# A change to a kernel

A Trainium2 kernel in raw Bass. Each change is traced through the code before it is run; then its result is given, and at the end why.

## The inputs

The reference program's inputs, by name, type and shape:

~~~text
L0_attn_x: float32 [16, 512, 128]
L0_attn_Wq: float32 [128, 128]
L0_attn_bq: float32 [128]
L0_attn_Wk: float32 [128, 128]
L0_attn_bk: float32 [128]
L0_attn_Wv: float32 [128, 128]
L0_attn_bv: float32 [128]
L0_attn_Wo: float32 [128, 128]
L0_attn_bo: float32 [128]
L0_attn_relative_k: float32 [255, 8]
L0_attn_relative_v: float32 [255, 8]
L0_ffn_router_w: float32 [128, 8]
L0_ffn_router_b: float32 [8]
L0_ffn_w1: float32 [8, 128, 256]
L0_ffn_b1: float32 [8, 256]
L0_ffn_w2: float32 [8, 256, 128]
L0_ffn_b2: float32 [8, 128]
L0_ffn_sw1: float32 [2, 128, 256]
L0_ffn_sb1: float32 [2, 256]
L0_ffn_sw2: float32 [2, 256, 128]
L0_ffn_sb2: float32 [2, 128]
~~~

## The kernel

This version passes the check below. Parts that the changes do not touch are left out, as marked.

~~~python
import math
from contextlib import ExitStack
import numpy as np
import concourse.bass as bass
from concourse import mybir
F32 = mybir.dt.float32
F16 = mybir.dt.float16
U32 = mybir.dt.uint32
U8 = mybir.dt.uint8
ALU = mybir.AluOpType
ACT = mybir.ActivationFunctionType
AX_X = mybir.AxisListType.X
P = 128
B, L, D = 16, 512, 128
H, DK = 16, 8
MAX_LEN = 128
NE, NS, HID = 8, 2, 256
EXPERTS = NS + NE
LN_EPS = 1e-5
SCALE = float(np.float32(1.0) / np.sqrt(DK).astype(np.float32))
PAIRS = B // 2
TOK = 2 * L
QT = 4
QUADS = 8
ROWS = QT * QUADS
STEPS = L // ROWS
# ... lines 27 to 29 left out
RK_COLS = 2 * L - QT
RV_COLS = (L - ROWS) + L
# ... lines 32 to 42 left out
FAR_COLS = (RT - FAR) * P
KEYS = L + FAR_COLS
START = 1
W_SCALE = 64.0
# ... lines 47 to 50 left out
IDENT = 36
# ... lines 52 to 55 left out
CHUNKS = 2 * EXPERTS
IN_PAIR = 5
def chunk_in(pair, s, first_step):
    n = pair * IN_PAIR + s - first_step
    return n if first_step <= s < first_step + IN_PAIR and n < CHUNKS else None
OWN = {(0, 1): "values0", (1, 0): "values1"}
FIRST_LOADS = {1: (0, 0), 2: (0, 1), 3: (0, 2), 11: (1, 0), 12: (1, 1), 13: (1, 2)}
# ... lines 63 to 69 left out
def attention_ffn(nc, x, w_qkv, cols, rows, wo_t, bo, rk_win, rv_win, rw, rb, w1, w2, b2,
                  sw1, sw2, sb2, b1_cols, consts, rel_scratch, out):
    with ExitStack() as ctx:
        def sb(name, shape, dt=F32):
            return ctx.enter_context(nc.sbuf_tensor(name, shape, dt))
        def sem(name):
            return ctx.enter_context(nc.semaphore(name))
# ... lines 77 to 81 left out
        m4, iota8, ident = const[:, M4:M4 + 4], const[:, IOTA:IOTA + NE], const[:, IDENT:IDENT + P]
# ... lines 83 to 85 left out
        w_qkv_s = sb("w_qkv_s", [P, 3, D])
        wq_s, wk_s, wv_s = (w_qkv_s[:, i, :] for i in range(3))
        wo_s = sb("wo_s", [P, D])
        cols_s, rows_s = sb("cols_s", [P, 3]), sb("rows_s", [P, 3, D])
# ... lines 90 to 92 left out
        bo_row = sb("bo_row", [P, D])
        rk_split = sb("rk_split", [REL_K, RK_COLS], F16)
        rw_s = sb("rw_s", [P, NE])
        rw_split = sb("rw_split", [P, 2, NE], F16)
        rb_row = sb("rb_row", [P, NE])
        w1_h, w1_l = (sb(n, [P, EXPERTS, HID], F16) for n in ("w1_h", "w1_l"))
        w2_h, w2_l = (sb(n, [P, EXPERTS, 2, D], F16) for n in ("w2_h", "w2_l"))
        b1_s = sb("b1_s", [P, EXPERTS, 2])
        b2_s = sb("b2_s", [EXPERTS, D])
        half_pow = sb("half_pow", [P, 8])
        e_const = sb("e_const", [P, TPB])
        settled, settled_rows = sb("settled", [P, 1]), sb("settled_rows", [P, 4])
        stats = sb("stats", [P, 8, 6])
        mv = sb("mv", [P, 8, 2])
# ... lines 107 to 113 stand in the diff
        keys = [sb(f"keys{i}", [P, 8 * KEYS], F16) for i in range(2)]
        k_both = [a[:, 0:4 * KEYS].rearrange("p (h b c) -> p h b c", h=2, b=2) for a in keys]
        k_hi = [a[:, 4 * KEYS:6 * KEYS].rearrange("p (b c) -> p b c", b=2) for a in keys]
        k_swap = [a[:, 6 * KEYS:8 * KEYS].rearrange("p (b c) -> p b c", b=2) for a in keys]
        v_s = sb("v_s", [P, 8, D])
        v_far = sb("v_far", [P, 2, RT - FAR, D])
# ... lines 120 to 125 stand in the diff
        rv_step = sb("rv_step", [P, RT, ROWS * DK])
        neg_max = sb("neg_max", [P, QUADS])
        row_sum = [sb(f"row_sum{i}", [P, STEPS * QUADS]) for i in range(2)]
        inv_all = sb("inv_all", [P, 2, PAIRS * STEPS * QUADS], F16)
        head_rows, head_scaled = sb("head_rows", [P, 2, H]), sb("head_scaled", [P, 2, H])
        probs = sb("probs", [P, QUADS, L])
        probs_t = [sb(f"probs_t{i}", [P, QUADS, RT, P]) for i in range(2)]
        w1_s = attn_t[:, 3 * TOK:3 * TOK + EXPERTS * HID].rearrange("p (e h) -> p e h", e=EXPERTS)
        w2_s = attn_t[:, 3 * TOK + EXPERTS * HID:3 * TOK + 2 * EXPERTS * HID].rearrange("p (e k d) -> p e k d", e=EXPERTS, k=2)
        rk3 = probs[0:REL_K, 5:7, :].rearrange("p a c -> p (a c)")[:, 0:RK_COLS]
        v_masked = sb("v_masked", [P, 2 * ROWS, 4])
# ... lines 137 to 143 stand in the diff
        x1 = q_f[:, 0:TPB * D].rearrange("p (t d) -> p t d", d=D)
        free = keys[0][:].bitcast(F32)
        acc = free[:, 0:8 * D].rearrange("p (s t d) -> p s t d", s=2, t=TPB)
        h_t = free[:, 8 * D:8 * D + 2 * L].rearrange("p (s c) -> p s c", s=2)
# ... lines 148 to 157 left out
        chosen = sb("chosen", [P, TPB, EXPERTS])
        pick = sb("pick", [P, TPB, 2, NE])
        neg_mean, shift = sb("neg_mean", [P, TPB]), sb("shift", [P, TPB])
        comb = sb("comb", [P, 2, TPB, EXPERTS])
        comb_split = sb("comb_split", [P, TPB, 3, 32], F16)
        comb_t = sb("comb_t", [3 * 32, L], F16)
        b2_split = sb("b2_split", [3 * 32, D], F16)
        split = keys[0][:, 8 * L:12 * L].rearrange("p (a s c) -> p a s c", a=2, s=2)
        h_hi, h_lo = split[:, 0], split[:, 1]
# ... lines 167 to 174 stand in the diff
        first_q_landed, first_k_landed, rk_high = sem("first_q_landed"), sem("first_k_landed"), sem("rk_high")
        x_batch_landed = sem("x_batch_landed")
        var_ready, rstd_ready, xn_ready, xn_tr = sem("var_ready"), sem("rstd_ready"), sem("xn_ready"), sem("xn_tr")
        xn_t_ready, proj_done, hi_ready = sem("xn_t_ready"), sem("proj_done"), sem("hi_ready")
        q_ready, k_ready, nat_ready = sem("q_ready"), sem("k_ready"), sem("nat_ready")
        nat_tr, q_split_low, v_ready = sem("nat_tr"), sem("q_split_low"), sem("v_ready")
        dve_link, ln_link, inv_link = sem("dve_link"), sem("ln_link"), sem("inv_link")
        k_low_ready, q_low_ready, v_far_ready = sem("k_low_ready"), sem("q_low_ready"), sem("v_far_ready")
        q_split_ready, q_rel_tr = sem("q_split_ready"), sem("q_rel_tr")
        q_rel_ready = sem("q_rel_ready")
        stat_ready, rv_landed = sem("stat_ready"), sem("rv_landed")
        score_done, max_done, exp_done, inv_done = sem("score_done"), sem("max_done"), sem("exp_done"), sem("inv_done")
        tr_done, evac_act, evac_dve = sem("tr_done"), sem("evac_act"), sem("evac_dve")
        av_done, rel_reduced, step_link = sem("av_done"), sem("rel_reduced"), sem("step_link")
        rel_tr, rel_t_ready = sem("rel_tr"), sem("rel_t_ready")
        rel_stored = (sem("rel_stored_even"), sem("rel_stored_odd"))
        rel_landed, rel_nat_tr, o_ready, wo_done = sem("rel_landed"), sem("rel_nat_tr"), sem("o_ready"), sem("wo_done")
        inv_t_done, pool_link = sem("inv_t_done"), sem("pool_link")
        spread_ready = sem("spread_ready")
        ffn_link, x1_var, x1_rstd = sem("ffn_link"), sem("x1_var"), sem("x1_rstd")
        hn_ready, hn_tr, h_ready = sem("hn_ready"), sem("hn_tr"), sem("h_ready")
        h_low, hid_high, hid_low = sem("h_low"), sem("hid_high"), sem("hid_low")
        gate_done, gap_ready, comb_ready = sem("gate_done"), sem("gap_ready"), sem("comb_ready")
        comb_tr, comb_t_ready, bias_done, bias_added = sem("comb_tr"), sem("comb_t_ready"), sem("bias_done"), sem("bias_added")
# ... lines 199 to 211 stand in the diff
        counted = (bias_added, h_low, hid_high, inv_link, q_copies_landed, k_copies_landed, x_batch_landed, av_done, bias_done, comb_ready, comb_t_ready, comb_tr,
                   evac_act, evac_dve, exp_done, ffn_link, final_ready, gap_ready, gate_done,
# ... lines 214 to 216 left out
                   stat_ready, step_link, stored, tr_done, up_done, pool_link, spread_ready, inv_t_done,
                   wo_done, x1_rstd, x1_var, y_used)
        counted_back = (down_done, hid_low)
# ... lines 220 to 231 stand in the diff
            sp.dma_start(x_pair[:], x_rows[0, :, :, :]).then_inc(x_landed, 16)
            load(const[:], consts)
            load(w_qkv_s[:], w_qkv)
            load(cols_s[:], cols)
# ... lines 236 to 241 left out
                sp.sem_inc(semaphore, START)
            for semaphore in counted_back:
# ... lines 244 to 255 stand in the diff
                    for dst, src in ((bo_row, bo), (rb_row, rb)):
                        load_ffn(dst[:], src.partition_broadcast(P))
                    load_ffn(b1_s[:], b1_cols)
                    load_ffn(b2_s[0:NS, :], sb2)
                    load_ffn(b2_s[NS:, :], b2)
            def value_window(pair, s):
                blocks = rv_win[:, ROWS * DK * s:ROWS * DK * s + RT * P * DK].rearrange("p (t c) -> p t c", t=RT)
                sp.wait_ge(av_done, START + pair * STEPS + s)
                sp.dma_start(rv_step[:], blocks[:, :, 0:ROWS * DK]).then_inc(rv_landed, 16)
            def store_rel(pair, row, s):
                sp.wait_ge(rel_t_ready, START + pair * STEPS + s + 1)
                for half in range(2):
                    cols = slice((2 * s + half) * P, (2 * s + half + 1) * P)
                    sp.dma_start(rel_scratch[bass.ds(row, 32), cols], rel_t[32 * half:32 * half + 32, s % 2, :]).then_inc(rel_stored[s % 2], 16)
            def first_queries(cols, landed):
                def part(rows):
                    return rows.rearrange("p (b c) -> p b c", b=2)[:, :, cols]
                sp.wait_ge(hi_ready, START + 2)
                for half in range(2):
# ... lines 275 to 290 stand in the diff
                for half in range(2):
# ... lines 292 to 301 stand in the diff
                    for piece, source in enumerate((k_hi[parity], k_lo)):
                        sp.dma_start(k_both[parity][64 * piece:64 * piece + 64, half, b, :], source[64 * half:64 * half + 64, b, :]).then_inc(k_copies_landed, 16)
                    sp.dma_start(k_swap[parity][64 - 64 * half:128 - 64 * half, b, :], k_hi[parity][64 * half:64 * half + 64, b, :]).then_inc(k_copies_landed, 16)
            def pair_windows(pair, parity, first, ahead):
                row = sp.snap(sp.to_reg(pair * 32))
# ... lines 307 to 310 left out
                for s in range(STEPS):
# ... lines 312 to 315 left out
                    if s >= 3:
                        store_rel(pair, row, s - 3)
# ... lines 318 to 325 left out
                    if not ahead and s in FIRST_LOADS:
                        b, part = FIRST_LOADS[s]
                        if part == 0:
                            if b == 0:
                                sp.wait_ge(q_split_low, START + PAIRS * 2)
# ... lines 331 to 343 left out
            rel_rows = rel_scratch.rearrange("(b h) (t p d) -> b t p h d", h=H, p=P, d=DK)
# ... lines 345 to 358 left out
            def load_next(b):
                sp.wait_ge(rel_nat_tr, START + b)
# ... lines 361 to 371 stand in the diff
                pair_windows(2 * i + 2, 0, False, True)
            pair_windows(PAIRS - 1, 1, False, False)
            value_window(PAIRS - 1, STEPS - 1)
            row_last = sp.snap(sp.to_reg((PAIRS - 1) * 32))
            for s in range(STEPS - 3, STEPS):
                store_rel(PAIRS - 1, row_last, s)
            for half in rel_stored:
                sp.wait_ge(half, START + PAIRS * STEPS * 16)
# ... lines 380 to 387 left out
        def _(pool):
# ... lines 389 to 391 left out
            nc.gpsimd.memset(comb[:], 1.0 / NS / W_SCALE).then_inc(setup_pool, 1)
            nc.gpsimd.memset(chosen[:], 1.0 / NS).then_inc(setup_pool, 1)
# ... lines 394 to 396 left out
            nc.gpsimd.memset(per_scale[:], 1.0 / W_SCALE).then_inc(setup_pool, 1)
            nc.gpsimd.memset(comb_split[:], 0.0).then_inc(setup_pool, 1)
            nc.gpsimd.memset(b2_split[:], 0.0).then_inc(setup_pool, 1)
# ... lines 400 to 403 left out
            def normalised(pair):
                pool.wait_ge(rstd_ready, START + pair + 1)
                for t in range(8):
# ... lines 407 to 412 stand in the diff
            def split_low(pair, b):
                pool.wait_ge(q_split_ready, START + pair * 2 + b + 1)
                natural = q_nat[:, b, :].rearrange("p (l h d) -> p h l d", l=QT, d=DK)
                nc.gpsimd.tensor_tensor(q_split[:, b, :, 2, :, :], natural, q_split[:, b, :, 0, :, :], ALU.subtract).then_inc(q_split_low, 1)
            def far_values(pair, b):
                pool.wait_ge(v_ready, START + pair * 2 + b + 1)
                nc.gpsimd.tensor_tensor(v_far[:, b, :, :], v_s[:, b * RT + FAR:b * RT + RT, :],
                                        rv_last_row[:].unsqueeze(1).broadcast_to([P, RT - FAR, D]), ALU.add).then_inc(v_far_ready, 1)
            def spread_high(s):
                rows = q_twice[:].rearrange("p a (b c) -> p (a b) c", b=2)[:, :, s * ROWS:(s + 1) * ROWS]
                nc.gpsimd.tensor_tensor(stat_hi[s % 2][:].rearrange("p a b q (l h) -> p (a b) (q l) h", h=DK),
                                        rows.unsqueeze(3).broadcast_to([P, 4, ROWS, DK]),
                                        mask8h[:].unsqueeze(1).unsqueeze(1).broadcast_to([P, 4, ROWS, DK]), ALU.mult).then_inc(stat_ready, 1)
            def spread_low(s):
                for odd in range(2):
                    rows = q_lo_pair[:, odd, :].rearrange("p (b q o l) -> p b o q l", b=2, o=2, l=QT)[:, :, odd, s * DUOS:(s + 1) * DUOS, :]
                    out = stat_lo[s % 2][:].rearrange("p b (q o) (l h) -> p b o q l h", o=2, h=DK)[:, :, odd, :, :, :]
                    for b in range(2):
                        last = nc.gpsimd.tensor_tensor(out[:, b, :, :, :], rows[:, b, :, :].unsqueeze(3).broadcast_to([P, DUOS, QT, DK]),
                                                       mask8h[:].unsqueeze(1).unsqueeze(1).broadcast_to([P, DUOS, QT, DK]), ALU.mult)
                    last.then_inc(stat_ready, 1)
            def spread_relative(s):
                quads = q_rel[:, s * QUADS:(s + 1) * QUADS, :, :].rearrange("k q g h -> k (q g) h")
                nc.gpsimd.tensor_tensor(
                    stat_rel[s % 2][:].rearrange("k q g l h -> k (q g) l h"),
                    quads.unsqueeze(2).broadcast_to([REL_K, QUADS * 4, QT, DK]),
                    mask4h[0:REL_K].unsqueeze(1).broadcast_to([REL_K, QUADS * 4, QT, DK]), ALU.mult).then_inc(stat_ready, 1)
            def deviations_after(b):
                pool.wait_ge(x1_var, START + b + 1)
                nc.gpsimd.tensor_tensor(var_eps[:, 0:TPB], mv[:, 0:TPB, 1], eps[:], ALU.add).then_inc(pool_link, 1)
                nc.gpsimd.tensor_tensor(neg_mean[:], mv[:, 0:TPB, 0], minus_one[:], ALU.mult).then_inc(pool_link, 1)
# ... lines 444 to 446 left out
                nc.gpsimd.tensor_tensor(shift[:], neg_mean[:], rstd[:, 0:TPB], ALU.mult).then_inc(x1_rstd, 1)
            def gate_exponentials(b):
                pool.wait_ge(gap_ready, START + b * 2 + 2)
                nc.gpsimd.tensor_tensor(e_pair[:, :, 1], e_const[:], gap[:], ALU.pow).then_inc(pool_link, 1)
                pool.wait_ge(pool_link, START + b * POOL_LINKS + 4)
# ... lines 452 to 457 stand in the diff
                else:
                    pool.wait_ge(q_copies_landed, START + (pair + 1) * COPIES * 16)
                for s in range(STEPS):
                    if first and s == GROUP_STEPS:
                        pool.wait_ge(q_copies_landed, START + COPIES * 16)
# ... lines 463 to 472 left out
                            pool.wait_ge(q_rel_ready, START + pair * 4 + 4)
                        spread_relative(s)
# ... lines 475 to 480 stand in the diff
                    if ahead and s == 14:
                        split_low(pair + 1, 0)
# ... lines 483 to 495 left out
            for i in range(PAIRS // 2 - 1):
                pair_steps(2 * i + 1, False, True)
                pair_steps(2 * i + 2, False, True)
            pair_steps(PAIRS - 1, False, False)
            def gate_weights(b, slot):
                pool.wait_ge(pool_link, START + b * POOL_LINKS + 6)
                nc.gpsimd.tensor_tensor(prob2[:], e_pair[:], e_sum[:].unsqueeze(2).broadcast_to([P, TPB, 2]), ALU.mult).then_inc(pool_link, 1)
                pool.wait_ge(pool_link, START + b * POOL_LINKS + 7)
                nc.gpsimd.tensor_tensor(pick[:], pick[:], prob2[:].unsqueeze(3).broadcast_to([P, TPB, 2, NE]), ALU.mult).then_inc(pool_link, 1)
                pool.wait_ge(pool_link, START + b * POOL_LINKS + 8)
                nc.gpsimd.tensor_tensor(chosen[:, :, NS:], pick[:, :, 0, :], pick[:, :, 1, :], ALU.add).then_inc(pool_link, 1)
# ... lines 507 to 509 left out
                nc.gpsimd.tensor_copy(comb_split[:, :, 0:3:2, 0:EXPERTS], chosen[:].unsqueeze(2).broadcast_to([P, TPB, 2, EXPERTS])).then_inc(pool_link, 1)
                pool.wait_ge(pool_link, START + b * POOL_LINKS + 10)
                nc.gpsimd.tensor_tensor(comb_split[:, :, 1, 0:EXPERTS], chosen[:], comb_split[:, :, 0, 0:EXPERTS],
                                        ALU.subtract).then_inc(comb_ready, 1)
# ... lines 514 to 533 left out
        def _(act):
            def rows_t(pair, half, bank):
                act.wait_ge(xn_tr, START + pair * 2 + half + 1)
                nc.scalar.activation(xn_t[:, half * L:(half + 1) * L], ps[:, bank, :], ACT.Copy).then_inc(xn_t_ready, 1)
            def plain_keys(pair, b, bank):
                act.wait_ge(proj_done, START + pair * 6 + b + 1)
                nc.scalar.activation(q_f[:, b * L:(b + 1) * L], ps[:, bank, :], ACT.Copy).then_inc(k_ready, 1)
            def high_keys(pair, parity, b):
                act.wait_ge(k_ready, START + pair * 2 + b + 1)
                plain = q_f[:, b * L:(b + 1) * L]
                nc.scalar.activation(k_hi[parity][:, b, FAR_COLS:KEYS], plain, ACT.Identity, bias=bks_col[:, 0:1])
                nc.scalar.activation(k_hi[parity][:, b, 0:FAR_COLS], plain[:, FAR * P:L], ACT.Identity, bias=bk_far_col[:, 0:1]).then_inc(hi_ready, 1)
            def natural_queries(pair, b, bank):
                act.wait_ge(nat_tr, START + pair * 2 + b + 1)
                nc.scalar.activation(q_nat[:, b, :], ps[:, bank, :], ACT.Copy).then_inc(nat_ready, 1)
            def queries(pair, b, bank):
                act.wait_ge(k_low_ready, START + pair * 2 + b + 1)
                act.wait_ge(proj_done, START + pair * 6 + 2 + b + 1)
                nc.scalar.activation(q_f[:, b * L:(b + 1) * L], ps[:, bank, :], ACT.Identity, bias=bq_col[:, 0:1]).then_inc(q_ready, 1)
            def high_queries(pair, b):
                act.wait_ge(q_ready, START + pair * 2 + b + 1)
                nc.scalar.activation(q_hi[:, b * L:(b + 1) * L], q_f[:, b * L:(b + 1) * L], ACT.Copy).then_inc(hi_ready, 1)
            def first_high_queries(b):
                act.wait_ge(q_ready, START + b + 1)
                nc.scalar.activation(q_hi[:, b * L:(b + 1) * L], q_f[:, b * L:(b + 1) * L], ACT.Copy).then_inc(hi_ready, 1)
            def first_high_keys(b, bank):
                act.wait_ge(proj_done, START + 2 + b + 1)
# ... lines 561 to 569 stand in the diff
                act.wait_ge(q_rel_tr, START + pair * 4 + b * 2 + half + 1)
                nc.scalar.activation(q_rel[:, :, b * 2 + half, :], bank_h(bank, 8 * P)[0:REL_K, :].rearrange("k (h q) -> k q h", h=DK),
                                     ACT.Copy).then_inc(q_rel_ready, 1)
            def evacuate(pair, s, j):
                for q in (IN_ROUND * j + 2, IN_ROUND * j + 3):
                    act.wait_ge(tr_done, START + pair * TILES + s * QUADS + q + 1)
                    nc.scalar.activation(probs_t[s % 2][:, q, :, :].rearrange("p r c -> p (r c)"), ps[:, tr_bank(q), :], ACT.Copy).then_inc(evac_act, 1)
# ... lines 577 to 584 left out
            def normalised(b, slot):
                act.wait_ge(x1_rstd, START + b + 1)
                for t in range(TPB):
                    last = nc.scalar.activation(x1[:, t, :], acc[:, slot, t, :], ACT.Identity, bias=shift[:, t:t + 1], scale=rstd[:, t:t + 1])
                last.then_inc(hn_ready, 1)
            def first_h(bank):
                act.wait_ge(hn_tr, START + 1)
                nc.scalar.activation(h_t[:, 0, :], ps[:, bank, :], ACT.Copy).then_inc(h_ready, 1)
                nc.scalar.activation(h_hi[:, 0, :], ps[:, bank, :], ACT.Copy).then_inc(h_ready, 1)
            def score_round(pair, parity, s, j, first, ahead):
# ... lines 595 to 612 left out
                if j == 1:
                    evacuate(pair, s, 0)
                elif s:
# ... lines 616 to 622 stand in the diff
                    high_keys(pair + 1, 1 - parity, j)
                if ahead and j == 1 and s in (12, 13):
                    high_queries(pair + 1, s - 12)
# ... lines 626 to 634 left out
            def prepare_h(b, slot):
                act.wait_ge(hn_tr, START + b + 1)
                nc.scalar.activation(h_t[:, slot, :], ps[:, 0, :], ACT.Copy).then_inc(h_ready, 1)
                nc.scalar.activation(h_hi[:, slot, :], ps[:, 0, :], ACT.Copy).then_inc(h_ready, 1)
            def hidden(b, slot, e):
                n = slot * EXPERTS + e
                act.wait_ge(hid_low, SLOTS + b * EXPERTS + e - SLOTS + 1)
                for k in range(2):
                    act.wait_ge(up_done, START + b * 20 + e * 2 + k + 1)
                    nc.scalar.activation(hid[:, n % SLOTS, k, :], ps[:, up_bank(e, k), :], ACT.Gelu, bias=b1_s[:, e, k:k + 1],
                                         scale=1.0 / W_SCALE).then_inc(gelu_done, 1)
                act.wait_ge(down_done, SLOTS + b * EXPERTS + e - SLOTS + 1)
                act.wait_ge(gelu_done, START + b * 20 + e * 2 + 2)
                nc.scalar.activation(hid_h[:, n % SLOTS, :, :], hid[:, n % SLOTS, :, :], ACT.Copy).then_inc(hid_high, 1)
            def batch(b, slot, ahead):
                for e in range(EXPERTS):
# ... lines 651 to 657 left out
            def prepare_weights(b):
                act.wait_ge(comb_tr, START + b + 1)
                nc.scalar.activation(comb_t[:], bank_h(0, L)[0:3 * 32, :], ACT.Copy).then_inc(comb_t_ready, 1)
            act.wait_ge(loaded, 16 * LOADS)
            nc.scalar.activation(rk_split[:], rk3, ACT.Copy).then_inc(rk_high, 1)
# ... lines 663 to 665 left out
            for b in range(2):
                first_high_queries(b)
# ... lines 668 to 673 stand in the diff
            pair_steps(0, 0, True, True)
            for i in range(PAIRS // 2 - 1):
                pair_steps(2 * i + 1, 1, False, True)
                pair_steps(2 * i + 2, 0, False, True)
            pair_steps(PAIRS - 1, 1, False, False)
            last_step(PAIRS - 1)
            act.wait_ge(ffn_loaded, 16 * FFN_LOADS)
# ... lines 681 to 686 left out
        def _(dve):
# ... lines 688 to 712 left out
            def low_keys(pair, parity, b):
                dve.wait_ge(hi_ready, START + pair * 4 + b + 1)
                plain = q_f[:, b * L:(b + 1) * L]
                nc.vector.scalar_tensor_tensor(k_lo[:, b, FAR_COLS:KEYS], plain, bks_col[:, 0:1], k_hi[parity][:, b, FAR_COLS:KEYS], ALU.add, ALU.subtract)
                nc.vector.scalar_tensor_tensor(k_lo[:, b, 0:FAR_COLS], plain[:, FAR * P:L], bk_far_col[:, 0:1], k_hi[parity][:, b, 0:FAR_COLS],
                                               ALU.add, ALU.subtract).then_inc(k_low_ready, 1)
            def first_normalised():
                dve.wait_ge(rstd_ready, START + 1)
                for t in range(8):
                    nc.vector.tensor_scalar(x_pair[:, t, :], x_pair[:, t, :], mv[:, t, 0:1], rstd[:, t:t + 1],
                                            ALU.subtract, ALU.mult).then_inc(xn_ready, 1)
# ... lines 724 to 726 left out
            def first_low_queries(b):
                dve.wait_ge(hi_ready, START + b + 1)
                cols = slice(b * L, (b + 1) * L)
                nc.vector.tensor_tensor(q_lo[:, cols], q_f[:, cols], q_hi[:, cols], ALU.subtract).then_inc(q_low_ready, 1)
            def first_low_keys(b, bank):
                dve.wait_ge(hi_ready, START + 2 + b + 1)
# ... lines 733 to 745 stand in the diff
                nc.vector.tensor_copy(q_split[:, b, :, 0, :, :], natural).then_inc(dve_link, 1)
                dve.wait_ge(dve_link, START + pair * 2 + b + 1)
                nc.vector.tensor_copy(q_split[:, b, :, 1, :, :], q_split[:, b, :, 0, :, :]).then_inc(q_split_ready, 1)
            def first_relative_queries(b, bank):
                dve.wait_ge(q_rel_tr, START + b * 2 + 2)
                nc.vector.tensor_copy(q_rel[:, :, b * 2 + 1, :],
                                      bank_h(bank, 8 * P)[0:REL_K, :].rearrange("k (h q) -> k q h", h=DK)).then_inc(q_rel_ready, 1)
            def values(pair, b, bank):
                dve.wait_ge(proj_done, START + pair * 6 + 5 + b)
                nc.vector.tensor_tensor(v_s[:, b * 4:b * 4 + 4, :], ps[:, bank, :].rearrange("p (t c) -> p t c", t=RT),
                                        bv_row[:].unsqueeze(1).broadcast_to([P, RT, D]), ALU.add).then_inc(v_ready, 1)
# ... lines 757 to 765 left out
            def mask_products(pair, s):
                dve.wait_ge(av_done, START + pair * STEPS + s + 1)
                nc.vector.tensor_tensor(v_masked[:], ps[:, AV_BANK, 0:256].rearrange("p (c h) -> p c h", h=4),
                                        m4.unsqueeze(1).broadcast_to([P, 2 * ROWS, 4]), ALU.mult).then_inc(step_link, 1)
                nc.vector.tensor_tensor(r_masked[:], ps[:, AV_BANK, 256:512].rearrange("p (g l h) -> p g l h", l=QT, h=DK),
                                        m4.unsqueeze(1).unsqueeze(3).broadcast_to([P, 8, QT, DK]), ALU.mult).then_inc(step_link, 1)
# ... lines 772 to 785 left out
            def score_round(pair, parity, s, j, first, ahead):
# ... lines 787 to 818 left out
                else:
                    if products:
                        rel_out(*trailing)
                    evacuate(pair, s, 0)
# ... lines 823 to 834 stand in the diff
                        first_statistics()
                    if (s, j) == (9, 1):
# ... lines 837 to 862 left out
            def choice_picks(b, link):
                link.wait()
                link(nc.vector.tensor_copy(top_f[:], top_i[:, :, 0:2]))
                nc.vector.tensor_tensor(gap[:], top8[:, :, 1], top8[:, :, 0], ALU.subtract).then_inc(gap_ready, 1)
# ... lines 867 to 875 left out
            def first_division(bank):
                dve.wait_ge(ffn_link, START + 1)
                dve.wait_ge(inv_t_done, START + 1)
                nc.vector.tensor_tensor(by_query(o_sum_t), ps[:, bank, :].rearrange("p (l c) -> p l c", l=QT), by_query(o_sum_t), ALU.mult).then_inc(o_ready, 1)
# ... lines 880 to 883 left out
            def first_rows():
                dve.wait_ge(ffn_link, START + 2)
                nc.vector.tensor_tensor(acc[:, 0, :, :], x1, bo_row[:].unsqueeze(1).broadcast_to([P, TPB, D]), ALU.add).then_inc(ffn_link, 1)
# ... lines 887 to 897 left out
            def first_low():
                dve.wait_ge(h_ready, START + 2)
                nc.vector.tensor_tensor(h_lo[:, 0, :], h_t[:, 0, :], h_hi[:, 0, :], ALU.subtract).then_inc(h_low, 1)
            def first_gates(bank):
                dve.wait_ge(gate_done, START + 1)
                sums = ps[:, bank, 0:TPB * 2 * NE].rearrange("p (t a e) -> p t a e", t=TPB, a=2)
                nc.vector.scalar_tensor_tensor(gates[:], sums[:, :, 0, :], 1.0 / W_SCALE, rb_row[:].unsqueeze(1).broadcast_to([P, TPB, NE]),
                                               ALU.mult, ALU.add).then_inc(ffn_link, 1)
# ... lines 906 to 916 stand in the diff
                high, low = (inv_all[:, a, bass.ds(pair * STEPS * QUADS, STEPS * QUADS)] for a in range(2))
                dve.wait_ge(inv_link, START + pair * 2 + 1)
                nc.vector.tensor_scalar(high, row_sum[parity][:], INV_SCALE, None, ALU.mult).then_inc(inv_link, 1)
                dve.wait_ge(inv_link, START + pair * 2 + 2)
                nc.vector.scalar_tensor_tensor(low, row_sum[parity][:], INV_SCALE, high, ALU.mult, ALU.subtract).then_inc(inv_done, 1)
# ... lines 922 to 939 left out
            def prepare_attention(b, link):
# ... lines 941 to 944 left out
                nc.vector.tensor_tensor(by_query(o_sum_t), ps[:, 1, :].rearrange("p (l c) -> p l c", l=QT), by_query(o_sum_t), ALU.mult).then_inc(o_ready, 1)
# ... lines 946 to 1016 left out
            def setup():
                nc.vector.tensor_reduce(head_rows[:].rearrange("p b (a h) -> p (b a) h", a=2),
                                        ident.rearrange("p (c l h) -> p c h l", l=QT, h=DK), op=ALU.add, axis=AX_X).then_inc(setup_dve, 1)
                dve.wait_ge(setup_dve, SETUP_FIRST + 1)
                nc.vector.tensor_scalar(head_scaled[:], head_rows[:], 1.0 / INV_SCALE, None, ALU.mult).then_inc(setup_dve, 1)
                dve.wait_ge(rk_high, 1)
                nc.vector.tensor_tensor(rk_split[32:64, :], rk3[32:64, :], rk_split[32:64, :], ALU.subtract).then_inc(setup_dve, 1)
# ... lines 1024 to 1043 left out
            pair_steps(0, 0, True, True)
            for i in range(PAIRS // 2 - 1):
                pair_steps(2 * i + 1, 1, False, True)
# ... lines 1047 to 1057 stand in the diff
                batch(2 * i, 0, True)
                batch(2 * i + 1, 1, True)
            batch(B - 2, 0, True)
            batch(B - 1, 1, False)
        @block.tensor
        def _(pe):
            pe.wait_ge(loaded, 16 * LOADS)
# ... lines 1065 to 1153 left out
            def first_terms(parity, s, q):
                group = s // GROUP_STEPS
                for b in range(2):
                    for half in range(2):
                        at = b * 64 + half * 32
# ... lines 1159 to 1167 left out
            def low_terms(parity, s, p):
                group = s // GROUP_STEPS
                for q, source in ((2 * p, k_hi[parity]), (2 * p + 1, k_swap[parity])):
                    for b in range(2):
                        for half in range(2):
                            at, row = b * 64 + half * 32, 64 * (half ^ (q % 2))
# ... lines 1174 to 1214 left out
            def value_products(pair, s, b):
# ... lines 1216 to 1224 left out
                for rt, (block, far) in enumerate(group_blocks(group)):
                    for g in range(4):
                        at = b * 64 + (g // 2) * 32
                        cols = probs_t[s % 2][:, :, rt, at:at + 32].rearrange("p q (l h) -> p q l h", l=QT)[:, :, :, (g % 2) * 4:(g % 2) * 4 + 4]
# ... lines 1229 to 1245 left out
            def score_round(pair, parity, s, j, first, ahead):
# ... lines 1247 to 1273 left out
                if piece == "spread":
                    pe.wait_ge(spread_ready, START + 2)
                    spread_reciprocals(0, 0, 0, PIECE_BANK)
                if piece == "output":
                    pe.wait_ge(ffn_loaded, 16 * FFN_LOADS)
                    prepare_output(0, PIECE_BANK)
# ... lines 1280 to 1285 stand in the diff
                    if s >= 2:
                        rel_transposes(pair, s - 2)
# ... lines 1288 to 1297 left out
            def last_step(pair):
                s = STEPS - 1
# ... lines 1300 to 1306 stand in the diff
                rel_transposes(pair, s - 1)
                up(0, 0, 1)
# ... lines 1309 to 1322 left out
            def spread_reciprocals(b, parity, pair, bank):
                for l in range(QT):
                    for low in range(2):
                        last = nc.tensor.matmul(ps[:, bank, l * P:(l + 1) * P], spread_rows[parity][:, l, :, :].rearrange("p h d -> p (h d)"),
                                                inv_all[:, low, bass.ds(pair * STEPS * QUADS, STEPS * QUADS)], start=low == 0, stop=low == 1)
# ... lines 1328 to 1342 left out
            def prepare_gates(b, slot, bank):
# ... lines 1344 to 1346 left out
                for t in range(TPB):
                    cols = slice(t * P, (t + 1) * P)
# ... lines 1349 to 1366 left out
            def up(b, slot, e):
                if e == 0:
                    pe.wait_ge(h_low, START + b + 1)
                for k in range(2):
                    if b is not first_batch or e >= 2:
                        pe.wait_ge(gelu_done, START + b * 20 + e * 2 + k - 3)
                    cols = slice(k * P, (k + 1) * P)
# ... lines 1374 to 1443 left out
def relative_windows(table_k, table_v):
    n = 2 * MAX_LEN - 1
    def at(apart):
        index = apart + MAX_LEN - 1
        return np.clip(np.where(index < 0, index + n, index), 0, n - 1)
    rows, cols = np.arange(QT)[:, None], np.arange(RK_COLS)[None, :]
    keys = table_k[at(cols - (L - QT) - rows)]
    rk = np.ascontiguousarray(keys.transpose(0, 2, 1).reshape(QT * DK, RK_COLS))
    part, cols = np.arange(P)[:, None], np.arange(RV_COLS)[None, :]
    rv = np.ascontiguousarray(table_v[at(part - cols + (L - P))].reshape(P, RV_COLS * DK))
    return rk, rv
def constants():
    row = np.arange(P)[:, None]
# ... lines 1457 to 1491 left out
~~~

## The check

Each version is built for the chip and then run in the instruction-level simulator with its race detector on. The run must end, and the outputs must be finite and agree with the reference within bounds. A version can fail by a data race, a semaphore race, a deadlock, NaN or inf, wrong values, a read of memory that it has not written, or a refusal by the build. The simulator fills memory that was never written with NaN and refuses most reads of bytes that still belong to an earlier tile.

## Change 1, to the kernel above

~~~diff
--- before.py
+++ after.py
@@ -107,7 +107,7 @@
         var_eps = sb("var_eps", [P, 8])
         rstd = sb("rstd", [P, 8])
         xn_t = sb("xn_t", [P, TOK])
-        q_hi, q_lo = (sb(n, [P, TOK], F16) for n in ("q_hi", "q_lo"))
+        q_hi = sb("q_hi", [P, TOK], F16)
         k_lo = sb("k_lo", [P, 2, KEYS], F16)
         q_twice = sb("q_twice", [P, 2, TOK], F16)
         q_f = sb("q_f", [P, TOK])
@@ -120,6 +120,7 @@
         q_split = sb("q_split", [P, 2, H, 3, QT, DK], F16)
         q_rel = sb("q_rel", [REL_K, P, 4, DK], F16)
         q_lo_pair = sb("q_lo_pair", [P, 2, TOK], F16)
+        q_lo = q_lo_pair[:, 0, :]
         stat_hi = [sb(f"stat_hi{i}", [P, 2, 2, QUADS, ROWS], F16) for i in range(2)]
         stat_lo = [sb(f"stat_lo{i}", [P, 2, QUADS, ROWS], F16) for i in range(2)]
         stat_rel = [sb(f"stat_rel{i}", [REL_K, QUADS, 4, QT, DK], F16) for i in range(2)]
@@ -137,7 +138,8 @@
         r_masked = sb("r_masked", [P, 8, QT, DK])
         rel_o = sb("rel_o", [P, 4, 32])
         rel_t = sb("rel_t", [64, 2, P])
-        spread_rows = [a[:, 0:QT * D].rearrange("p (l h d) -> p l h d", l=QT, h=H) for a in (q_hi, q_lo)]
+        spread_other = sb("spread_other", [P, QT * D], F16)
+        spread_rows = [a[:, 0:QT * D].rearrange("p (l h d) -> p l h d", l=QT, h=H) for a in (q_hi, spread_other)]
         rel_nat = x_pair[:, TPB:2 * TPB, :].rearrange("p t (h d) -> p t h d", h=H)
         q_nat = x_pair[:].rearrange("p (b t) d -> p b (t d)", b=2)
         o_sum_t = xn_t[:, 0:L]
@@ -167,8 +169,8 @@
         halves = probs_t[0][:].rearrange("p q r c -> p (q r c)").bitcast(F16).rearrange("p (a s k c) -> p a s k c", a=2, s=SLOTS, k=2)
         hid_h, hid_l = halves[:, 0], halves[:, 1]
         hid = probs[:].rearrange("p (e k) c -> p e k c", e=SLOTS)
-        loaded, w_loaded, ffn_loaded = sem("loaded"), sem("w_loaded"), sem("ffn_loaded")
-        w_high, w_low = sem("w_high"), sem("w_low")
+        loaded, w1_loaded, w2_loaded, ffn_loaded = sem("loaded"), sem("w1_loaded"), sem("w2_loaded"), sem("ffn_loaded")
+        w_high, w_low, ffn_setup = sem("w_high"), sem("w_low"), sem("ffn_setup")
         setup_dve = sem("setup_dve")
         setup_pool = sem("setup_pool")
         x_landed, q_copies_landed, k_copies_landed = sem("x_landed"), sem("q_copies_landed"), sem("k_copies_landed")
@@ -199,13 +201,12 @@
         up_done, gelu_done, down_done, y_used = sem("up_done"), sem("gelu_done"), sem("down_done"), sem("y_used")
         final_ready, stored = sem("final_ready"), sem("stored")
         LOADS = 5
-        W_LOADS = 6
         FFN_LOADS = 7
         SETUP_FIRST, SETUP_DVE = 6, 9
         SETUP_POOL = 11
         POOL_LINKS = 10
         STAT_OPS = 4
-        COPIES = 8
+        COPIES = 6
         KEY_COPIES = 12
         counted_first = (ln_link, var_ready, rstd_ready, xn_ready, xn_tr, xn_t_ready, proj_done, q_ready, hi_ready, nat_tr, nat_ready, dve_link, k_ready, q_low_ready, k_low_ready,
                    q_split_ready, q_split_low, q_rel_tr, q_rel_ready)
@@ -220,12 +221,18 @@
         block = ctx.enter_context(nc.Block())
         def bank_h(bank, n):
             return ps[:, bank, :].bitcast(F16)[:, 0:n]
+        def first_keys(queue, b, cols, landed):
+            queue.wait_ge(k_low_ready, START + b + 1)
+            for half in range(2):
+                for piece, source in enumerate((k_hi[0], k_lo)):
+                    queue.dma_start(k_both[0][64 * piece:64 * piece + 64, half, b, cols], source[64 * half:64 * half + 64, b, cols]).then_inc(landed, 16)
+                queue.dma_start(k_swap[0][64 - 64 * half:128 - 64 * half, b, cols], k_hi[0][64 * half:64 * half + 64, b, cols]).then_inc(landed, 16)
         @block.sync
         def _(sp):
             def load(dst, src):
                 sp.dma_start(dst, src).then_inc(loaded, 16)
-            def load_w(dst, src):
-                sp.dma_start(dst, src).then_inc(w_loaded, 16)
+            def load_w(dst, src, landed):
+                sp.dma_start(dst, src).then_inc(landed, 16)
             def load_ffn(dst, src):
                 sp.dma_start(dst, src).then_inc(ffn_loaded, 16)
             x_rows = x.rearrange("(n t p) d -> n p t d", t=8, p=P)
@@ -244,12 +251,12 @@
                 sp.sem_inc(semaphore, SLOTS)
             def load_weights(s):
                 if s == 1:
-                    load_w(w1_s[:, 0:NS, :], sw1.rearrange("e d h -> d e h"))
-                    load_w(w1_s[:, NS:, :], w1.rearrange("e d h -> d e h"))
+                    load_w(w1_s[:, 0:NS, :], sw1.rearrange("e d h -> d e h"), w1_loaded)
+                    load_w(w1_s[:, NS:, :], w1.rearrange("e d h -> d e h"), w1_loaded)
                 if s in (2, 3):
                     k = s - 2
-                    load_w(w2_s[:, 0:NS, k, :], sw2[:, k * P:(k + 1) * P, :].rearrange("e h d -> h e d"))
-                    load_w(w2_s[:, NS:, k, :], w2[:, k * P:(k + 1) * P, :].rearrange("e h d -> h e d"))
+                    load_w(w2_s[:, 0:NS, k, :], sw2[:, k * P:(k + 1) * P, :].rearrange("e h d -> h e d"), w2_loaded)
+                    load_w(w2_s[:, NS:, k, :], w2[:, k * P:(k + 1) * P, :].rearrange("e h d -> h e d"), w2_loaded)
                 if s == 4:
                     load_ffn(wo_s[:], wo_t)
                     load_ffn(rw_s[:], rw)
@@ -275,16 +282,8 @@
                     for copy in range(2):
                         sp.dma_start(part(q_twice[64 * copy:64 * copy + 64, half, :]), part(q_hi[64 * half:64 * half + 64, :])).then_inc(landed, 16)
                 sp.wait_ge(q_low_ready, START + 2)
-                for odd in range(2):
-                    for half in range(2):
-                        at = 64 * (half ^ odd)
-                        sp.dma_start(part(q_lo_pair[at:at + 64, odd, :]), part(q_lo[64 * half:64 * half + 64, :])).then_inc(landed, 16)
-            def first_keys(b, cols, landed):
-                sp.wait_ge(k_low_ready, START + b + 1)
                 for half in range(2):
-                    for piece, source in enumerate((k_hi[0], k_lo)):
-                        sp.dma_start(k_both[0][64 * piece:64 * piece + 64, half, b, cols], source[64 * half:64 * half + 64, b, cols]).then_inc(landed, 16)
-                    sp.dma_start(k_swap[0][64 - 64 * half:128 - 64 * half, b, cols], k_hi[0][64 * half:64 * half + 64, b, cols]).then_inc(landed, 16)
+                    sp.dma_start(part(q_lo_pair[64 - 64 * half:128 - 64 * half, 1, :]), part(q_lo[64 * half:64 * half + 64, :])).then_inc(landed, 16)
             def copy_queries(pair):
                 sp.wait_ge(stat_ready, START + pair * STEPS * STAT_OPS)
                 sp.wait_ge(hi_ready, START + pair * 4 + 4)
@@ -292,10 +291,8 @@
                     for copy in range(2):
                         sp.dma_start(q_twice[64 * copy:64 * copy + 64, half, :], q_hi[64 * half:64 * half + 64, :]).then_inc(q_copies_landed, 16)
                 sp.wait_ge(q_low_ready, START + pair * 2 + 2)
-                for odd in range(2):
-                    for half in range(2):
-                        at = 64 * (half ^ odd)
-                        sp.dma_start(q_lo_pair[at:at + 64, odd, :], q_lo[64 * half:64 * half + 64, :]).then_inc(q_copies_landed, 16)
+                for half in range(2):
+                    sp.dma_start(q_lo_pair[64 - 64 * half:128 - 64 * half, 1, :], q_lo[64 * half:64 * half + 64, :]).then_inc(q_copies_landed, 16)
             def copy_keys(pair, parity, b):
                 sp.wait_ge(k_low_ready, START + pair * 2 + b + 1)
                 for half in range(2):
@@ -361,11 +358,10 @@
                 sp.wait_ge(x1_var, START + b)
                 load_rel(b)
             first_queries(slice(0, P), first_q_landed)
-            for b in range(2):
-                first_keys(b, slice(0, L), first_k_landed)
+            first_keys(sp, 1, slice(0, L), first_k_landed)
             first_queries(slice(P, L), q_copies_landed)
             for b in range(2):
-                first_keys(b, slice(L, KEYS), k_copies_landed)
+                first_keys(sp, b, slice(L, KEYS), k_copies_landed)
             pair_windows(0, 0, True, True)
             for i in range(PAIRS // 2 - 1):
                 pair_windows(2 * i + 1, 1, False, True)
@@ -407,6 +403,7 @@
                     nc.gpsimd.tensor_scalar(x_pair[:, t, :], x_pair[:, t, :], mv[:, t, 0:1], rstd[:, t:t + 1],
                                             ALU.subtract, ALU.mult).then_inc(xn_ready, 1)
             def low_queries(pair, b):
+                pool.wait_ge(stat_ready, START + pair * STEPS * STAT_OPS)
                 pool.wait_ge(hi_ready, START + pair * 4 + 2 + b + 1)
                 cols = slice(b * L, (b + 1) * L)
                 nc.gpsimd.tensor_tensor(q_lo[:, cols], q_f[:, cols], q_hi[:, cols], ALU.subtract).then_inc(q_low_ready, 1)
@@ -452,6 +449,16 @@
                 nc.gpsimd.tensor_tensor(e_sum[:], e_pair[:, :, 0], e_pair[:, :, 1], ALU.add).then_inc(pool_link, 1)
                 pool.wait_ge(pool_link, START + b * POOL_LINKS + 5)
                 nc.gpsimd.tensor_tensor(e_sum[:], e_sum[:], minus_one[:], ALU.pow).then_inc(pool_link, 1)
+            def low_weights(n):
+                pool.wait_ge(w_high, n + 1)
+                if n < EXPERTS:
+                    high, low, weights = w1_h[:, n, :], w1_l[:, n, :], w1_s[:, n, :]
+                else:
+                    high, low, weights = w2_h[:, n - EXPERTS, :, :], w2_l[:, n - EXPERTS, :, :], w2_s[:, n - EXPERTS, :, :]
+                nc.gpsimd.tensor_tensor(low, weights, high, ALU.subtract).then_inc(w_low, 1)
+            def spread_heads(b):
+                nc.gpsimd.tensor_tensor(spread_rows[b], head_scaled[:, b, :].unsqueeze(1).unsqueeze(3).broadcast_to([P, QT, H, DK]),
+                                        m4.unsqueeze(2).unsqueeze(3).broadcast_to([P, QT, H, DK]), ALU.mult).then_inc(spread_ready, 1)
             def pair_steps(pair, first, ahead):
                 if first:
                     pool.wait_ge(first_q_landed, COPIES * 16)
@@ -475,6 +482,11 @@
                     if s == 2:
                         for b in range(2):
                             far_values(pair, b)
+                    chunk = chunk_in(pair, s, 3)
+                    if chunk is not None:
+                        low_weights(chunk)
+                    if not ahead and s in (3, 4):
+                        spread_heads(s - 3)
                     if ahead and s == 8:
                         deviations(pair + 1)
                         normalised(pair + 1)
@@ -561,9 +573,10 @@
                 nc.scalar.activation(k_hi[0][:, b, FAR_COLS:KEYS], ps[:, bank, :], ACT.Identity, bias=bks_col[:, 0:1]).then_inc(k_ready, 1)
                 nc.scalar.activation(k_hi[0][:, b, 0:FAR_COLS], ps[:, bank, FAR * P:L], ACT.Identity, bias=bk_far_col[:, 0:1]).then_inc(hi_ready, 1)
             def high_weights(n):
-                act.wait_ge(w_loaded, 32 if n < EXPERTS else 16 * W_LOADS)
+                act.wait_ge(w1_loaded if n < EXPERTS else w2_loaded, (2 if n < EXPERTS else 4) * 16)
                 high, weights = (w1_h[:, n, :], w1_s[:, n, :]) if n < EXPERTS else (w2_h[:, n - EXPERTS, :, :], w2_s[:, n - EXPERTS, :, :])
-                nc.scalar.activation(high, weights, ACT.Copy, scale=W_SCALE).then_inc(w_high, 1)
+                nc.scalar.activation(high, weights, ACT.Copy, scale=W_SCALE)
+                nc.scalar.activation(weights, weights, ACT.Copy, scale=W_SCALE).then_inc(w_high, 1)
             def relative_queries(pair, b, half, bank, first):
                 if not first:
                     act.wait_ge(stat_ready, START + (pair * STEPS - 1) * STAT_OPS + 1)
@@ -616,7 +629,7 @@
                     evacuate(pair, s - 1, 1)
                 elif not first:
                     evacuate(pair - 1, STEPS - 1, 1)
-                chunk = chunk_in(pair, s, 3)
+                chunk = chunk_in(pair, s, 2)
                 if j == 0 and chunk is not None:
                     high_weights(chunk)
                 if ahead and s == 10:
@@ -668,6 +681,7 @@
             for b in range(2):
                 natural_queries(0, b, 6 + b)
                 first_high_keys(b, 2 + b)
+            first_keys(act, 0, slice(0, L), first_k_landed)
             for b in range(2):
                 relative_queries(0, b, 0, 2 * b, True)
             act.wait_ge(setup_dve, SETUP_DVE)
@@ -733,13 +747,6 @@
                 nc.vector.scalar_tensor_tensor(k_lo[:, b, FAR_COLS:KEYS], ps[:, bank, :], bks_col[:, 0:1], k_hi[0][:, b, FAR_COLS:KEYS], ALU.add, ALU.subtract)
                 nc.vector.scalar_tensor_tensor(k_lo[:, b, 0:FAR_COLS], ps[:, bank, FAR * P:L], bk_far_col[:, 0:1], k_hi[0][:, b, 0:FAR_COLS],
                                                ALU.add, ALU.subtract).then_inc(k_low_ready, 1)
-            def low_weights(n):
-                dve.wait_ge(w_high, n + 1)
-                if n < EXPERTS:
-                    high, low, weights = w1_h[:, n, :], w1_l[:, n, :], w1_s[:, n, :]
-                else:
-                    high, low, weights = w2_h[:, n - EXPERTS, :, :], w2_l[:, n - EXPERTS, :, :], w2_s[:, n - EXPERTS, :, :]
-                nc.vector.scalar_tensor_tensor(low, weights, W_SCALE, high, ALU.mult, ALU.subtract).then_inc(w_low, 1)
             def split_queries(pair, b):
                 dve.wait_ge(nat_ready, START + pair * 2 + b + 1)
                 natural = q_nat[:, b, :].rearrange("p (l h d) -> p h l d", l=QT, d=DK)
@@ -823,12 +830,7 @@
                     evacuate(pair, s, 1)
                 if (s, j) == (0, 1) and not first:
                     reciprocals(pair - 1, 1 - parity)
-                chunk = chunk_in(pair, s, 7)
-                if j == 1 and chunk is not None:
-                    low_weights(chunk)
                 if not ahead:
-                    if (s, j) == (3, 1):
-                        spread_heads()
                     if (s, j) == (8, 1):
                         first_rows()
                     if (s, j) == (9, 0):
@@ -906,11 +908,6 @@
                 dve.wait_ge(ffn_link, START + 5)
                 nc.vector.scalar_tensor_tensor(gates[:], sums[:, :, 1, :], 1.0 / W_SCALE, gates[:], ALU.mult, ALU.add).then_inc(ffn_link, 1)
             first_links = Links(ffn_link, 6)
-            def spread_heads():
-                dve.wait_ge(q_copies_landed, START + PAIRS * COPIES * 16)
-                for b in range(2):
-                    nc.vector.tensor_tensor(spread_rows[b], head_scaled[:, b, :].unsqueeze(1).unsqueeze(3).broadcast_to([P, QT, H, DK]),
-                                            m4.unsqueeze(2).unsqueeze(3).broadcast_to([P, QT, H, DK]), ALU.mult).then_inc(spread_ready, 1)
             def reciprocals(pair, parity):
                 dve.wait_ge(exp_done, START + (pair + 1) * TILES)
                 nc.vector.reciprocal(row_sum[parity][:], row_sum[parity][:]).then_inc(inv_link, 1)
@@ -1047,11 +1044,11 @@
                 pair_steps(2 * i + 2, 0, False, True)
             dve.wait_ge(ffn_loaded, 16 * FFN_LOADS)
             for row in (0, 1):
-                nc.vector.tensor_scalar(b2_split[32 * row:32 * row + EXPERTS, :], b2_s[:], W_SCALE, None, ALU.mult).then_inc(w_low, 1)
-            nc.vector.tensor_scalar(rw_split[:, 0, :], rw_s[:], W_SCALE, None, ALU.mult).then_inc(w_low, 1)
-            dve.wait_ge(w_low, CHUNKS + 3)
-            nc.vector.scalar_tensor_tensor(b2_split[64:64 + EXPERTS, :], b2_s[:], W_SCALE, b2_split[0:EXPERTS, :], ALU.mult, ALU.subtract).then_inc(w_low, 1)
-            nc.vector.scalar_tensor_tensor(rw_split[:, 1, :], rw_s[:], W_SCALE, rw_split[:, 0, :], ALU.mult, ALU.subtract).then_inc(w_low, 1)
+                nc.vector.tensor_scalar(b2_split[32 * row:32 * row + EXPERTS, :], b2_s[:], W_SCALE, None, ALU.mult).then_inc(ffn_setup, 1)
+            nc.vector.tensor_scalar(rw_split[:, 0, :], rw_s[:], W_SCALE, None, ALU.mult).then_inc(ffn_setup, 1)
+            dve.wait_ge(ffn_setup, 3)
+            nc.vector.scalar_tensor_tensor(b2_split[64:64 + EXPERTS, :], b2_s[:], W_SCALE, b2_split[0:EXPERTS, :], ALU.mult, ALU.subtract).then_inc(ffn_setup, 1)
+            nc.vector.scalar_tensor_tensor(rw_split[:, 1, :], rw_s[:], W_SCALE, rw_split[:, 0, :], ALU.mult, ALU.subtract).then_inc(ffn_setup, 1)
             pair_steps(PAIRS - 1, 1, False, False)
             last_step(PAIRS - 1, 1)
             for i in range(B // 2 - 1):
@@ -1280,6 +1277,7 @@
                 if piece == "hidden":
                     prepare_h(0, PIECE_BANK)
                 if piece == "gates":
+                    pe.wait_ge(ffn_setup, 5)
                     prepare_gates(0, 0, PIECE_BANK)
                 here = (pair, s, j, first, ahead)
                 if j == 1:
@@ -1300,7 +1298,8 @@
                 value_products(pair, s - 1, 1)
                 relative_products(pair, s - 1, 1)
                 transposes(pair, s, 1, False)
-                pe.wait_ge(w_low, CHUNKS + 5)
+                pe.wait_ge(w_low, CHUNKS)
+                pe.wait_ge(ffn_setup, 5)
                 up(0, 0, 0)
                 value_products(pair, s, 0)
                 relative_products(pair, s, 0)
~~~

### Trace

1. The hunks in order.
 - `q_lo` loses its own [128, 1024] F16 buffer and becomes plane 0 of `q_lo_pair`.
 - `spread_rows[1]` moves to a new `spread_other` [128, 512] F16.
 - `w_loaded` splits into `w1_loaded` and `w2_loaded`; `ffn_setup` is new; `W_LOADS` goes; `COPIES` goes from 8 to 6.
 - `first_keys` takes a queue. Batch 0 of the first column range is issued by ACT, batch 1 by SP.
 - `load_weights` names its semaphore.
 - `first_queries` and `copy_queries` drop the odd=0 low copies.
 - `low_queries` gains a wait on `stat_ready`.
 - `low_weights` and `spread_heads` move from DVE to Pool, at s 3..7 and s 3, 4.
 - `high_weights` also scales the weights in place, one step earlier.
 - DVE FFN setup counts on `ffn_setup`. PE waits for it in "gates" and in `last_step`.

2. Space. `q_lo` gives back 2048 B per partition and `spread_other` takes 1024 B. Usage falls.

3. Low copies. The old odd=0 copy had `at = 64 * half`, a straight copy of `q_lo` to plane 0, which the alias now supplies. The old odd=1 copy put half 0 at 64..127 and half 1 at 0..63. The new `64 - 64 * half:128 - 64 * half` gives 64..127 and 0..63, the same. Source is plane 0 and destination plane 1, so they do not overlap.

4. Counts. `first_queries` issues 4 high and 2 low copies, 6 in all, and `copy_queries` also 6. Pool waits for `first_q_landed` at 96, then `q_copies_landed` at START+96, then START+(pair+1)*96. The last pair needs START+768, and 8 groups of 96 (the first from the P:L range) give 768. These agree.

5. Does `spread_low` read plane 0 of pair 0 before it is written? Pool waits for all six `first_q_landed` copies, and SP issues the two low ones only after `sp.wait_ge(q_low_ready, START + 2)`. Both DVE writes are then complete for all columns. For steps before `GROUP_STEPS` the columns of plane 0 beyond P are present too. Closed.

6. Is plane 0 overwritten for pair+1 while pair still needs it? Its readers are `spread_low` on Pool and the DMA to plane 1. The DMA is closed by the `q_copies_landed` wait at the start of the pair (in pair 0, by `first_q_landed` at the start and `q_copies_landed` at `s == GROUP_STEPS`). The spreads are closed by `pool.wait_ge(stat_ready, START + pair * STEPS * STAT_OPS)`, called with pair+1: for pair 1 it is START+64, all 16 steps of 4 increments. The write after the read is ordered.

7. Can that wait block Pool itself? `stat_ready` is incremented by Pool's own spreads: one in `spread_high`, two in `spread_low`, one in `spread_relative`. START+64 is reached once step 15's spreads have been issued and finished. A call placed before them would hang. The call is in a part left out. `split_low(pair + 1, 0)` at s == 14 precedes it at the earliest, and ACT supplies `high_queries` at s 12 and 13. A call in s == 15 after the spreads, or after the loop, is sound; one in s == 14 is not. This stays a risk, not a finding.

8. `first_keys` on ACT. It waits for `k_low_ready` START+1, from `first_low_keys(0)` on DVE, which waits for `hi_ready` START+2+1. ACT has issued both `first_high_queries` and both `first_high_keys` by then. DVE's order at that point is left out; the banks 2 and 3 of the keys are among those that such work must release early, and nothing printed makes `first_low_keys(0)` depend on a later ACT instruction. Both `k_hi` parts are complete, since DVE's wait on `hi_ready` covers them.

9. `first_k_landed` is raised from two queues: 6 copies on ACT for b 0 and 6 on SP for b 1, in total 12 = `KEY_COPIES`. The Trainium skill says DMAs of different queues are not ordered, so only a wait for the full 192 is sound. That waiter is left out; a full-count wait cannot be met by a different set. A partial wait would be a semaphore race, and no printed line shows one.

10. Weight loads. `w1_loaded` gets 2 increments of 16 at s 1 and ACT waits for 32. `w2_loaded` gets 2 at s 2 and 2 at s 3, and ACT waits for 64. No other DMA raises either, so both waits are total. ACT's first chunk is now at pair 0, s 2, j 0. The SP value window before that load waits for an early `av_done`, which needs nothing from ACT's step 2. No cycle.

11. In-place scaling. ACT writes `high` from `64*w`, then overwrites `weights` with `64*w`. The second instruction only reads and writes the weights, and the first writes a different buffer. Is a same-engine stale read possible? The second does not read what the first wrote. Pool's `weights - high` waits for `w_high` n+1, raised by the second, with the first ahead of it on the same queue. Multiplying by 64 is exact, so low equals the old `W_SCALE*w - high`.

12. Chunk pairing. ACT does n = 5*pair + s - 2 and Pool n = 5*pair + s - 3. Pair 0: ACT n 0 at s 2, Pool n 0 at s 3. Pair 2, s 5: ACT 13, Pool 12. Pair 3: ACT 19 at s 6, Pool 19 at s 7. Each Pool wait looks back one step. `w_low` ends at 20 = `CHUNKS`, which PE waits for.

13. Lifetime of the weights in `attn_t`. `w1_s` begins at column 3072 and `w2_s` ends at 8192, so the 1024-column blocks from 3 on overlap. Block 3 covers chunks 0..3, consumed in pair 0; block 4 chunks 4..7, consumed by pair 1; block 5 chunks 8..11, by pair 2; blocks 6 and 7 chunks 12..19, by pair 3. If pair p writes block p, the Pool reads are at least two pairs earlier. Later Pool spreads raise `stat_ready` and the later pairs' work hangs on those, which carries the order.

14. Pool operands. `low_weights` reads F32 and F16 SBUF and writes F16 SBUF; `spread_heads` reads F32 SBUF and writes F16. None touches PSUM. Each is elementwise in the same partitions, so the skill's warning about Q7 cores reading one another's partitions does not apply.

15. `spread_heads` writes `q_hi` in the last pair. Pool has waited for START+768 on `q_copies_landed`, the value the DVE version used. The last reader on Pool is its own `low_queries`, and SP issues the last low copies counted in that value only after `q_low_ready`. `head_scaled` comes from DVE setup: ACT waits for `setup_dve` 9 before its steps, and Pool later waits on ACT's `hi_ready`, so it is ordered. PE waits for `spread_ready` START+2, and Pool gives exactly two, at s 3 and 4. The printed waits give Pool no reason to need PE's piece first.

16. `ffn_setup`. DVE raises it 3 times, waits for 3, then twice more: 5. PE waits for 5 before the gates piece and in `last_step`. DVE issues all five before its last `pair_steps`, so PE cannot hang there. Separating it from `w_low` keeps Pool's and DVE's increments apart.

17. Weighing. The printed lines close on values, counts and order. The riskiest new access is `low_queries` writing plane 0, ordered by the new `stat_ready` wait. What remains is that wait's unseen call site (a hang if too early), then a partial wait on `first_k_landed`. Neither is shown. The forecast is a pass.

Verdict before the run: it passes the check (chance of passing: 77 in 100).

### Result

The version passed the check. It also gave the right result on a Trainium2 chip.

## Why change 1 passed

A near version failed with a semaphore race:

~~~text
SemaphoreRace: Activation (I-4718) waits for semaphore $101 w_loaded >= 32, which can be met by SP (I-180) (incremented it to 16), SP (I-181) (incremented it to 32) and also by SP (I-184) (incremented it to 48), SP (I-185) (incremented it to 64): on hardware the wait may pass after either.
~~~

From that version to this one (the hunks that bear on the fault; one other is left out):

~~~diff
--- before.py
+++ after.py
@@ -170,5 +170,5 @@
         hid_h, hid_l = halves[:, 0], halves[:, 1]
         hid = probs[:].rearrange("p (e k) c -> p e k c", e=SLOTS)
-        loaded, w_loaded, ffn_loaded = sem("loaded"), sem("w_loaded"), sem("ffn_loaded")
+        loaded, w1_loaded, w2_loaded, ffn_loaded = sem("loaded"), sem("w1_loaded"), sem("w2_loaded"), sem("ffn_loaded")
         w_high, w_low, ffn_setup = sem("w_high"), sem("w_low"), sem("ffn_setup")
         setup_dve = sem("setup_dve")
@@ -202,5 +202,4 @@
         final_ready, stored = sem("final_ready"), sem("stored")
         LOADS = 5
-        W_LOADS = 6
         FFN_LOADS = 7
         SETUP_FIRST, SETUP_DVE = 6, 9
@@ -233,6 +232,6 @@
             def load(dst, src):
                 sp.dma_start(dst, src).then_inc(loaded, 16)
-            def load_w(dst, src):
-                sp.dma_start(dst, src).then_inc(w_loaded, 16)
+            def load_w(dst, src, landed):
+                sp.dma_start(dst, src).then_inc(landed, 16)
             def load_ffn(dst, src):
                 sp.dma_start(dst, src).then_inc(ffn_loaded, 16)
@@ -253,10 +252,10 @@
             def load_weights(s):
                 if s == 1:
-                    load_w(w1_s[:, 0:NS, :], sw1.rearrange("e d h -> d e h"))
-                    load_w(w1_s[:, NS:, :], w1.rearrange("e d h -> d e h"))
+                    load_w(w1_s[:, 0:NS, :], sw1.rearrange("e d h -> d e h"), w1_loaded)
+                    load_w(w1_s[:, NS:, :], w1.rearrange("e d h -> d e h"), w1_loaded)
                 if s in (2, 3):
                     k = s - 2
-                    load_w(w2_s[:, 0:NS, k, :], sw2[:, k * P:(k + 1) * P, :].rearrange("e h d -> h e d"))
-                    load_w(w2_s[:, NS:, k, :], w2[:, k * P:(k + 1) * P, :].rearrange("e h d -> h e d"))
+                    load_w(w2_s[:, 0:NS, k, :], sw2[:, k * P:(k + 1) * P, :].rearrange("e h d -> h e d"), w2_loaded)
+                    load_w(w2_s[:, NS:, k, :], w2[:, k * P:(k + 1) * P, :].rearrange("e h d -> h e d"), w2_loaded)
                 if s == 4:
                     load_ffn(wo_s[:], wo_t)
@@ -574,5 +574,5 @@
                 nc.scalar.activation(k_hi[0][:, b, 0:FAR_COLS], ps[:, bank, FAR * P:L], ACT.Identity, bias=bk_far_col[:, 0:1]).then_inc(hi_ready, 1)
             def high_weights(n):
-                act.wait_ge(w_loaded, 32 if n < EXPERTS else 16 * W_LOADS)
+                act.wait_ge(w1_loaded if n < EXPERTS else w2_loaded, (2 if n < EXPERTS else 4) * 16)
                 high, weights = (w1_h[:, n, :], w1_s[:, n, :]) if n < EXPERTS else (w2_h[:, n - EXPERTS, :, :], w2_s[:, n - EXPERTS, :, :])
                 nc.scalar.activation(high, weights, ACT.Copy, scale=W_SCALE)
~~~

Change 1 moves ACT's first weight chunk from step 3 to step 2 (`chunk_in(pair, s, 2)`). The near version already had that and still raised one semaphore, `w_loaded`, by 16 for each of six loads. Its message says the wait for 32 can be met by I-180 and I-181, and also by I-184 and I-185, which took it to 48 and 64. By the printed calls those are likely the two `w1_s` loads at `s == 1` and the two `w2_s` loads at `k` = 0.

The DMA page of the Trainium skill gives the rule: the increment of 16 comes in parts, and DMAs in flight on one semaphore can fill each other's count. So 32 need not mean that `w1_s` has landed.

This version gives `w1_loaded` exactly two loads and waits for 2 × 16 = 32. `w2_loaded` gets four and is waited for at 4 × 16 = 64. Each wait is for everything its semaphore ever receives, so no mixture of increments can meet it early.

The kernel before change 1 also waited for 32 on the shared `w_loaded`, but first at step 3. Why that wait raised no race is not shown by the printed lines.

The trace in hindsight. The forecast was right. Step 10 decided it: two increments against 32, four against 64, and "No other DMA raises either, so both waits are total". Step 17 ranked other risks higher and did not name this as the place most likely to break.

Recounted, one statement is false. Step 15 calls START+768 "the value the DVE version used", but with the old `COPIES = 8` that version waited for START+1024. Each is the full total in its own version, so the order that step 15 claims is not affected.

Step 7 rested on the unseen call of `low_queries`, step 8 on DVE's unseen order, step 9 on an unseen waiter, step 10's "No cycle" on left-out SP lines, step 13 on "If pair p writes block p", and step 15 on an unseen last reader. The pass settles for this build that the call site in step 7 does not hang and that step 9's wait raises no semaphore race. The version has neither fault.

To carry over. When a change moves a wait on a DMA semaphore earlier, list every DMA that may by then be in flight on that semaphore. A wait below the full total is sound if the later loads are ordered after it or after the loads that it counts, or have their own semaphore.
